# A change to a kernel

A Trainium2 kernel in Tile. Each change is traced through the code before it is run; then its result is given, and at the end why.

## The inputs

From the reference program:

~~~python
kernel_name = 'mk_gnn_ffn_d2_gnn_r16_6a7632'
~~~

The reference program's inputs, by name, type and shape:

~~~text
x: float32 [3125, 256]
src: int32 [50000]
dst: int32 [50000]
L0_gnn_W: float32 [256, 512]
L0_gnn_b: float32 [256]
L0_ffn_Wg: float32 [8, 256]
L0_ffn_bg: float32 [8]
L0_ffn_W1: float32 [8, 1024, 256]
L0_ffn_b1: float32 [8, 1024]
L0_ffn_W2: float32 [8, 256, 1024]
L0_ffn_b2: float32 [8, 256]
L1_gnn_W1: float32 [256, 256]
L1_gnn_W2: float32 [256, 256]
L1_gnn_b: float32 [256]
L1_ffn_router_w: float32 [8, 256]
L1_ffn_w1: float32 [8, 256, 256]
L1_ffn_b1: float32 [8, 256]
L1_ffn_w2: float32 [8, 256, 256]
L1_ffn_b2: float32 [8, 256]
~~~

## The kernel

This version passes the check below. Parts that the changes do not touch are left out, as marked.

~~~python
from contextlib import ExitStack
import concourse.bass as bass
import concourse.tile as tile
from concourse import mybir
from concourse.masks import make_identity
from concourse._compat import with_exitstack
F32 = mybir.dt.float32
F16 = mybir.dt.float16
BF16 = mybir.dt.bfloat16
I32 = mybir.dt.int32
AF = mybir.ActivationFunctionType
OP = mybir.AluOpType
AX = mybir.AxisListType
P = 128
D = 256
N = 3125
T = (N + P - 1) // P
# ... lines 18 to 35 left out
HALVES = ((0, 14), (14, T))
UNITS = (4, 3)
# ... lines 38 to 40 left out
def tokens(h):
    t0, t1 = HALVES[h]
# ... lines 43 to 50 left out
GW = (T * GT + P - 1) // P
# ... lines 52 to 54 left out
BL = (E + B - 1) // B
def groups(n, size, first=0):
    return [(a, min(a + size, n)) for a in range(first, n, size)]
def run(steps):
    while True:
        try:
            next(steps)
        except StopIteration as end:
            return end.value
# ... lines 64 to 70 left out
def gnn_ffn_kernel(ctx: ExitStack, tc: tile.TileContext, x, src_a, src_d, dst_d, dst_row,
# ... lines 72 to 75 left out
    const = ctx.enter_context(tc.tile_pool(name="const", bufs=1))
    keep = ctx.enter_context(tc.tile_pool(name="keep", bufs=1))
    small = ctx.enter_context(tc.tile_pool(name="small", bufs=2))
    psum = ctx.enter_context(tc.tile_pool(name="psum", bufs=2, space=PSUM))
    dram = ctx.enter_context(tc.tile_pool(name="dram", bufs=1, space=bass.MemoryType.DRAM))
    def bank(shape, dtype, tag, bufs=2):
        return psum.tile(shape, dtype, tag=tag, name=tag, bufs=bufs)
# ... lines 83 to 85 left out
    in_order.enter_context(tc.manual_schedule(engines=ENGINES))
# ... lines 87 to 89 left out
    for a, b in groups(T - 1, 6):
# ... lines 91 to 122 left out
    nf = (BL + P - 1) // P
    fi = keep.tile([P, nf], I32)
# ... lines 125 to 128 left out
    before = const.tile([P, NE, NE], BF16)
# ... lines 130 to 153 left out
    fconst = of_first.enter_context(tc.tile_pool(name="fconst", bufs=1, side="right", reuse_waits="tile"))
# ... lines 155 to 166 left out
    nc.scalar.dma_start(out=fi[:, :nf - 1], in_=bass.AP(tensor=dst_row.tensor, offset=dst_row.offset,
                                                        ap=[[B, P], [B * P, nf - 1]]))
    nc.scalar.dma_start(out=fi[:BL - (nf - 1) * P, nf - 1:],
                        in_=bass.AP(tensor=dst_row.tensor, offset=dst_row.offset + (nf - 1) * B * P,
                                    ap=[[B, BL - (nf - 1) * P], [1, 1]]))
# ... lines 172 to 184 left out
    def clear_steps(ytab):
# ... lines 186 to 188 left out
        for a, b in groups(whole, 8):
# ... lines 190 to 193 left out
    def tables(h, layer, by_place=False, adds=False):
        rows = (FIXED[h] + XS * SX if by_place else HALVES[h][1] - HALVES[h][0]) * P
        return (dram.tile([rows, D], F32, name=f"xtab{layer}{h}{int(by_place)}"),
                dram.tile([2 * tokens(h), D], F32, name=f"ytab{layer}{h}") if not adds else None)
    tabs1 = [tables(h, 1) for h in range(2)]
# ... lines 199 to 218 left out
    def gate_products(pool):
        WT = pool.tile([P, 2, KD, KD, P], F32, name="WT", bufs=1)
        for w, W in enumerate((gWo, gWn)):
# ... lines 222 to 229 left out
        for w, W in enumerate((gWo, gWn)):
# ... lines 231 to 264 left out
    xp = of_norm.enter_context(tc.tile_pool(name="front", bufs=1, side="right", reuse_waits="tile"))
# ... lines 266 to 271 left out
    with tc.tile_pool(name="edges", bufs=2, reuse_waits="tile") as ep:
# ... lines 273 to 275 left out
        for i, a in enumerate((src_a, dst_row)):
            def edges(first, dims):
                return bass.AP(tensor=a.tensor, offset=a.offset + first, ap=dims + [[1, P]])
# ... lines 279 to 281 left out
        clears = [c for h in range(2) for c in (clear_steps(tabs1[h][1]),)]
# ... lines 283 to 306 left out
                tiles = ep.tile([P, 2, T, GP], BF16, name="tiles", bufs=3)
# ... lines 308 to 313 left out
        parts_e = groups(CD, P)
# ... lines 315 to 332 left out
        for g in range(NG):
# ... lines 334 to 347 left out
            hot, tiles = hots.pop(g)
# ... lines 349 to 368 left out
            if g > 1 and clears and next(clears[0], 0) == 0:
                clears.pop(0)
# ... lines 371 to 393 left out
        for t in range(NG, T + 1):
            norm_x(t - 1)
            if t <= HALVES[0][1]:
# ... lines 397 to 403 left out
        assert not any(next(c, 1) is None for c in clears)
    of_norm.close()
    def norm_stats(get, tiles_, tag, mv=None):
# ... lines 407 to 409 left out
        for i, t in enumerate(tiles_):
# ... lines 411 to 450 left out
    def gate_of_own(gp, t0, t1):
        shape = [P, t1 - t0, NE]
        mine = pre[:, t0:t1]
        part = gp.tile([P, HALVES[0][1], NE], F32, name="part")[:, :t1 - t0]
# ... lines 455 to 463 left out
    def gate_of_norm(gp, t0, t1):
        shape = [P, t1 - t0, NE]
        mine = pre[:, t0:t1]
        part = gp.tile([P, HALVES[0][1], NE], F32, name="part")[:, :t1 - t0]
# ... lines 468 to 472 left out
    def store_rows(xtab, h, t0, t1, xn):
        first = HALVES[h][0]
        nc.sync.dma_start(out=xtab[(t0 - first) * P:(t1 - first) * P, :].rearrange("(t p) d -> p t d", p=P),
# ... lines 476 to 503 left out
    class Scores:
        def __init__(self, rp, h, score=None):
            n = HALVES[h][1] - HALVES[h][0]
# ... lines 507 to 517 left out
    def route(*args):
        r = Routed(adds=True)
        for _ in route_steps(r, *args):
            pass
        return r
    def route_steps(r, rp, h, pl, layer, sc=None):
        t0, t1 = HALVES[h]
# ... lines 525 to 549 left out
        if t1 == T:
            nc.vector.tensor_scalar(sel[:, n - 1, :], sel[:, n - 1, :], real, None, OP.mult)
            nc.vector.tensor_scalar(best[:, n - 1, :], best[:, n - 1, :], real, None, OP.mult)
        selb = rp.tile([P, NE, n], BF16, name="selb")
        nc.vector.tensor_copy(selb, sel.rearrange("p t e -> p e t"))
        yield
        yield
        pp = bank([P, 2, NE, n], F32, "sa", 1)
        nc.tensor.matmul(pp[:, 0], upper_b, selb, start=True, stop=True)
        nc.tensor.matmul(pp[:, 1], all_b, selb, start=True, stop=True)
        yield
        yield
        count = rp.tile([P, NE * n], F32, name="count")
        nc.vector.tensor_copy(count, pp[:, 1].rearrange("p e t -> p (e t)"))
        upto = rp.tile([P, NE, n], F32, name="upto")
        flat = upto.rearrange("p e t -> p (e t)")
        nc.vector.tensor_tensor_scan(flat, ones_f[:, 0:1].to_broadcast([P, NE * n]), count, 0.0,
                                     OP.mult, OP.add)
        yield
        ends = upto[:, :, n - 1]
# ... lines 570 to 575 stand in the diff
        nc.vector.tensor_scalar(stop, shift, room - 0.5, None, OP.add)
        nc.vector.tensor_sub(shift[:, 1:], shift[:, 1:], ends[:, :NE - 1])
        yield
        extrai = rp.tile([P, NE], I32, name="extrai")
# ... lines 580 to 585 stand in the diff
        nc.vector.tensor_tensor_scan(r.last, ones_f[:, :NE], extras, 0.0, OP.mult, OP.add)
        r.over = r.last[0:1, NE - 1:]
        yield
        away = rp.tile([P, NE], F32, name="away")
# ... lines 590 to 595 stand in the diff
        yield
# ... lines 597 to 602 stand in the diff
        nc.vector.tensor_sub(one[1], sel, best)
        r.at = keep.tile([P, 2, n], F32, tag=f"at{layer}{h}", name="at")
        for i in range(2):
            yield
            got = rp.tile([P, n, NE], F32, name="got")
            nc.vector.tensor_mul(got, one[i], place.rearrange("p e t -> p t e"))
            nc.vector.tensor_reduce(r.at[:, i, :], got, AX.X, OP.add)
        yield
        r.weight = keep.tile([P, 2, n], F32, tag=f"weight{layer}{h}", name="weight")
        if t1 == T:
            none = rp.tile([P, 1], F32, name="none")
            nc.vector.tensor_scalar(none, real, -float(1 << 15), float(1 << 15), OP.mult, OP.add)
            nc.vector.tensor_scalar(r.at[:, :, n - 1], r.at[:, :, n - 1], none, None, OP.add)
        if not r.adds:
            yield from list_steps(r, rp, h, layer, 0, FIXED[h])
        if not softmax_first:
            sc.exps()
            yield
            yield
        comb = rp.tile([P, n, NE], F32, name="comb")
# ... lines 623 to 634 left out
        if r.adds:
            yield from list_steps(r, rp, h, layer, 0, FIXED[h])
        elif layer == 1:
            r.weight_x = keep.tile([P, 2, n], F32, tag=f"weightx{h}", name="weight_x")
            nc.vector.scalar_tensor_tensor(r.weight_x, r.at, FIXED[h] * P - 0.5, r.weight, OP.is_gt, OP.mult)
        yield
    def list_steps(r, rp, h, layer, c0, c1):
        t0, t1 = HALVES[h]
# ... lines 643 to 645 left out
        nc.vector.tensor_copy(ati, r.at)
# ... lines 647 to 665 left out
        parts = [(i, a, b) for i in range(2) for a, b in groups(n, r.part)]
# ... lines 667 to 670 left out
        for i, a, b in parts:
# ... lines 672 to 686 left out
            made.append((i, a, b, lane, col))
            if len(made) == 2:
                yield
                count(*made.pop(0))
# ... lines 691 to 699 left out
        put = keep.tile([P, nl], I32, tag=f"put{layer}{h}{c0}", name="put")
        take = keep.tile([P, nl], I32, tag=f"take{layer}{h}{c0}", name="take")
# ... lines 702 to 719 left out
    def extra_sets(rp, h, r, layer):
# ... lines 721 to 725 left out
        r.expert = keep.tile([1, XS], I32, tag=f"expert{layer}{h}", name="expert")
        nc.vector.tensor_scalar(r.expert, who, float(NE - 1), None, OP.min)
        for _ in list_steps(r, rp, h, layer, FIXED[h], FIXED[h] + XS * SX):
            pass
    def score_steps(sp, h, t0, t1, pl, Wt, xtab, also=None, kept=None, queue=nc.sync):
        first = HALVES[h][0]
        mv = norm_stats(lambda t: X[:, t, :], list(range(t0, t1)), "x")
        yield
        xn = kept if kept is not None else sp.tile([P, 5 if t1 - t0 > 1 else 1, D], F32, name="xn5" if t1 - t0 > 1 else "xn1")
# ... lines 735 to 740 left out
        for a, b in groups(t1 - t0, 2):
# ... lines 742 to 749 left out
            for i in range(a, b):
                for k in range(KD):
                    nc.tensor.matmul(pl[:, t0 + i - first, :], hT[:, i - a, k, :], Wt[:, k, :],
                                     start=(k == 0), stop=(k == KD - 1))
        if kept is None:
            queue.dma_start(out=xtab[(t0 - first) * P:(t1 - first) * P, :].rearrange("(t p) d -> p t d", p=P),
# ... lines 756 to 781 left out
    def experts(fp, sets, routed, tabs, weights, nh, act, beside=(), fresh=False, loaded=None, now=None,
# ... lines 783 to 788 left out
        at = [0, 0]
# ... lines 790 to 796 left out
        def expert(k):
# ... lines 798 to 800 left out
            if (h, x) not in who:
                mine = [i for g, _, i in sets if g == h and i is not None]
                _, regs = nc.values_load_multi_w_load_instructions(
# ... lines 804 to 811 left out
        for k, (h, e, x) in enumerate(sets):
            c, n = units(k)
            if routed[h].by_place:
                loads.append((k, h, c, n))
            else:
                gathers += [(k, h, c + j) for j in range(n)]
        def take(most, ahead=3):
            while loads and loads[0][0] < len(turned) + ahead and routed[loads[0][1]].done:
                k, h, c, n = loads.pop(0)
# ... lines 821 to 823 left out
            while most and gathers and routed[gathers[0][1]].done and at[0] < at[1] + 8:
                k, h, c = gathers.pop(0)
# ... lines 826 to 829 left out
                taken.setdefault(k, []).append(g)
                at[0] += 1
                most -= 1
        def turn(k):
            if k < len(sets):
# ... lines 835 to 844 left out
                if not routed[sets[k][0]].by_place:
                    at[1] += n
        with tc.manual_schedule(engines=ENGINES):
            if nh == 2:
                turned[0] = fp.tile([P, KD, max(UNITS) * P], F32, name="xs", bufs=1)
                first = fp.tile([P, nh, max(UNITS) * P], F32, name="hid", bufs=2)
# ... lines 851 to 857 left out
            for k, (h, e, x) in enumerate(sets):
                if now is not None:
                    now[0] = k
                c0, n = units(k)
                w1, bt, w2, b2t = loaded[k]
                hid = first if nh == 2 and k == 0 else fp.tile([P, nh, max(UNITS) * P], F32, name="hid",
# ... lines 864 to 906 left out
            for b in beside:
                for _ in b:
                    pass
    def results(fp, h, ytab, t0, t1, bufs=2):
        first = HALVES[h][0]
        y2 = fp.tile([P, 2, 2, D], F32, name="y2", bufs=bufs)
        whole = min(t1, T - 1)
        if whole > t0:
            nc.sync.dma_start(out=y2[:, :whole - t0],
                              in_=ytab[2 * (t0 - first) * P:2 * (whole - first) * P, :]
                              .rearrange("(t p i) d -> p t i d", p=P, i=2))
        if t1 == T:
            nc.sync.dma_start(out=y2[:LAST, T - 1 - t0],
                              in_=ytab[2 * (T - 1 - first) * P:, :].rearrange("(p i) d -> p i d", i=2))
        return y2
    def combine(h, weight, y2, t0, t):
        n = P if t < T - 1 else LAST
        i0 = t - HALVES[h][0]
        for i in range(2):
            nc.vector.scalar_tensor_tensor(X[:n, t, :], y2[:n, t - t0, i, :], weight[:n, i, i0:i0 + 1],
                                           X[:n, t, :], OP.mult, OP.add)
    def combine_all(fp, h, r, ytab, over):
        for t0, t1 in groups(HALVES[h][1], 2, HALVES[h][0]):
            y2 = results(fp, h, ytab, t0, t1)
            for t in range(t0, t1):
                combine(h, r.weight_x if over else r.weight, y2, t0, t)
# ... lines 933 to 937 left out
            nc.sync.dma_start(out=out[(T - 1) * P:, :], in_=X[:LAST, T - 1, :])
    atab = dram.tile([T, P, T * P], BF16, name="atab")
    itab = dram.tile([GW * P, W], F32, name="itab")
    missed = keep.tile([1, 1], F32)
    some_in = keep.tile([P, T], F32)
    qs = keep.tile([P, GW * P, 2], BF16)
    cs = keep.tile([P, GW * P, 2], BF16)
    def windows():
        with tc.tile_pool(name="windows", bufs=1, reuse_waits="tile") as wp:
            ff = wp.tile([P, nf], F32)
            nc.vector.tensor_copy(ff, fi)
            firsti = wp.tile([P, GW, P], I32, name="w0")
            nc.gpsimd.iota(firsti, pattern=[[W, GW * P]], base=0, channel_multiplier=0)
            first = wp.tile([P, GW * P], F16)
            nc.vector.tensor_copy(first, firsti.rearrange("p g l -> p (g l)"))
            pm = bank([P, GW], F32, "sa", 1)
            nc.tensor.matmul(pm, all_b, zero_b[:, :GW], start=True, stop=False)
            less = {}
            for j in range(nf + 1):
# ... lines 957 to 962 stand in the diff
                                         stop=(j == nf and g == GW - 1))
                yield
            begin_i = wp.tile([P, GW], I32)
            begin = wp.tile([P, GW], F32)
            nc.vector.tensor_scalar(begin, pm, -1.0, 0.0, OP.add, OP.max)
            nc.vector.tensor_scalar(begin_i, begin, float(NB - 1), None, OP.min)
            win = wp.tile([P, GW, 2, P], I32)
            for g in range(GW):
                nc.gpsimd.indirect_dma_start(
                    out=win[:, g].rearrange("p i l -> p (i l)"), out_offset=None,
                    in_=wtab.rearrange("c i l -> c (i l)"),
                    in_offset=bass.IndirectOffsetOnAxis(ap=begin_i[:, g:g + 1], axis=0))
            for _ in range(12):
                yield
            group = wp.tile([P, GW], I32)
            nc.gpsimd.iota(group, pattern=[[P, GW]], base=0, channel_multiplier=1)
            q = wp.tile([P, GW, P], I32, name="w0")
            nc.vector.tensor_scalar(q, win[:, :, 0, :], P - 1, None, OP.bitwise_and)
            qf = wp.tile([P, GW, P], F32)
# ... lines 982 to 1012 left out
            for g0, g1 in groups(GW, 4):
# ... lines 1014 to 1019 left out
    def total_in(sp, into):
# ... lines 1021 to 1023 left out
        for _ in range(8):
# ... lines 1025 to 1035 left out
    def count_edges(hp, t0, t1):
# ... lines 1037 to 1050 left out
        for _ in range(4):
            yield
        for i in range(2 * t0, 2 * t1):
            t = i // 2
            make(i + 1)
            hq, hc = hots.pop(i)
            if i % 2 == 0:
                at = hp.tile([P, T, P], BF16, name="at")
            g0 = i % 2 * n
            for g in range(0, n, 4):
# ... lines 1061 to 1063 left out
                nc.scalar.copy(at[:, :, W * (g0 + g):W * (g0 + g + 4)].rearrange("p i (g w) -> p i g w", w=W),
                               pa.rearrange("p g i w -> p i g w"))
                yield
            if i % 2:
                nc.scalar.dma_start(out=atab[t], in_=at.rearrange("p i d -> p (i d)"))
    weights1 = (fW1, fb1, fW2, fb2)
    weights2 = (mw1, mb1, mw2, mb2)
    tabs2 = [tables(h, 2, not h) for h in range(2)]
    placed = tabs1[0][1]
# ... lines 1073 to 1076 left out
    with tc.tile_pool(name="ffn", bufs=2, reuse_waits="tile") as fp:
        n = HALVES[0][1]
        others = list(range(n, T))
        of_edges = ExitStack()
        eb = of_edges.enter_context(tc.tile_pool(name="edge_rows", bufs=8, reuse_waits="tile"))
        er = {}
        gp_route = ExitStack()
        with tc.tile_pool(name="gnn", bufs=2, reuse_waits="tile") as gp:
# ... lines 1085 to 1095 left out
            def finish(t0, t1):
# ... lines 1097 to 1100 left out
                store_rows(tabs1[0][0], 0, t0, t1, xn)
                gate_of_norm(gp, t0, t1)
            def ranked(t0, t1):
                for _ in sc.ranked(t0, t1):
                    pass
            rp = gp_route.enter_context(tc.tile_pool(name="route", bufs=1, reuse_waits="tile"))
# ... lines 1107 to 1124 left out
            for _ in range(4):
                plus_own(others.pop(0), True)
# ... lines 1127 to 1130 left out
            for _ in range(2):
                plus_own(others.pop(0), True)
# ... lines 1133 to 1145 left out
            for i, _ in enumerate(route_steps(routed1[0], rp, 0, None, 1, sc)):
                if routed1[0].done or i in OWN_AT:
                    while others:
                        plus_own(others.pop(0), True)
# ... lines 1150 to 1153 left out
        def first_layer_rest():
            with tc.tile_pool(name="gnn_b", bufs=2, reuse_waits="tile") as gp:
                spans = groups(T, 4, n)
                z = {}
                for t0, t1 in spans:
# ... lines 1159 to 1167 left out
                    if t0 == n:
                        for _ in range(4):
                            yield
                for t0, t1 in spans[:2]:
# ... lines 1172 to 1174 left out
                for _ in range(9):
# ... lines 1176 to 1182 left out
                for t0, t1 in spans:
# ... lines 1184 to 1197 left out
                        yield
                    gate_of_norm(gp, t0, t1)
                    store_rows(tabs1[1][0], 1, t0, t1, xn)
                    yield
        def beside_first():
            yield from first_layer_rest()
            of_edges.close()
            with tc.tile_pool(name="route", bufs=1, reuse_waits="tile") as rp:
                sc = Scores(rp, 1, pre[:, n:])
                yield from sc.ranked(0, T - n)
                yield from route_steps(routed1[1], rp, 1, None, 1, sc)
            yield from windows()
            with tc.tile_pool(name="onehots", bufs=2, reuse_waits="tile") as hp:
                yield from total_in(hp, into)
                clears = [c for table in (tabs2[0][0], tabs2[0][1], tabs2[1][1]) for c in (clear_steps(table),)]
                for i, _ in enumerate(count_edges(hp, 0, T)):
                    if i % 10 == 9 and clears and next(clears[0], 0) == 0:
                        clears.pop(0)
                    yield
# ... lines 1217 to 1233 stand in the diff
                    combine(h, routed1[h].weight, y2, t0, t)
                    yield
                mv = stats[:, t0:t1, :]
                for i in range(t1 - t0):
                    st = small.tile([P, 6], F32, tag="st", name="st", bufs=4)
                    nc.vector.bn_stats(st, X[:, t0 + i, :])
                    nc.vector.bn_aggr(mv[:, i, :], st)
                nc.scalar.activation(mv[:, :, 1], mv[:, :, 1], AF.Sqrt, bias=eps)
                yield
                yield
                scale = small.tile([P, 5], F32, name="scale")
                nc.vector.reciprocal(mv[:, :, 1], mv[:, :, 1])
                nc.vector.tensor_mul(scale[:, :t1 - t0], mv[:, :, 1], deg[:, t0:t1])
                lines = []
                for t in range(t0, t1):
                    line = cp.tile([P, D], F32, name="line")
                    nc.vector.tensor_scalar(line, X[:, t, :], mv[:, t - t0, 0:1], scale[:, t - t0:t - t0 + 1],
                                            OP.subtract, OP.mult)
                    nc.scalar.copy(parts[:, t, 0, :], line)
                    lines.append(line)
                yield
                yield
                rests = []
                for t in range(t0, t1):
                    rest = cp.tile([P, D], F32, name="rest")
                    nc.vector.tensor_sub(rest, lines[t - t0], parts[:, t, 0, :])
                    nc.scalar.copy(parts[:, t, 1, :], rest)
                    rests.append(rest)
                yield
                yield
# ... lines 1264 to 1270 stand in the diff
        unfit = keep.tile([1, 1], F32)
        nc.vector.tensor_add(unfit, routed1[0].over, routed1[1].over)
        nc.vector.tensor_add(unfit, unfit, missed)
        unfit_i = keep.tile([1, 1], I32)
        nc.vector.tensor_copy(unfit_i, unfit)
    def dense_steps(gp, t, s, feat, some, emb, sq):
        both = gp.tile([P, 2, D], F32, name="both", bufs=2)
        nc.vector.scalar_tensor_tensor(both[:, 0, :], s, deg[:, t:t + 1], feat, OP.mult, OP.add)
        nc.vector.scalar_tensor_tensor(both[:, 1, :], s, deg[:, t:t + 1], feat, OP.mult, OP.mult)
        yield
        yield
        pt = bank([P, 2 * KD, P], F32, "tr")
        for k in range(2 * KD):
            nc.tensor.transpose(pt[:, k, :], both[:, k // KD, (k % KD) * P:(k % KD + 1) * P], ident)
        hT = gp.tile([P, 2 * KD, P], F32, name="hT4", bufs=2)
        nc.scalar.copy(hT, pt)
        yield
        yield
        po = bank([P, D], F32, "y")
# ... lines 1290 to 1302 left out
        yield
        yield
        nc.vector.tensor_scalar(sq[:, :n], sq[:, :n], 1e-12, None, OP.max)
        nc.vector.reciprocal(sq[:, :n], sq[:, :n])
        for t in range(t0, t1):
            nc.vector.scalar_tensor_tensor(X[:, t, :], emb[:, t - t0, :], sq[:, t - t0, :],
                                           X[:, t, :], OP.mult, OP.add)
    def plus_normed(t, xn):
        nc.gpsimd.tensor_add(X[:, t, :], X[:, t, :], xn)
    spares = []
    def spare_rows(pool):
        spares.clear()
        for h in range(2):
            each = pool.tile([P, FIXED[h] + XS * SX], I32, name=f"spare{h}", bufs=1)
            base = HALVES[1 - h][0] * P
            nc.gpsimd.iota(each[:, :FIXED[h]].rearrange("p (e u) -> p e u", e=NE), pattern=[[0, NE], [P, UNITS[h]]],
                           base=base, channel_multiplier=1)
            nc.gpsimd.iota(each[:, FIXED[h]:].rearrange("p (e u) -> p e u", e=XS), pattern=[[0, XS], [P, SX]],
                           base=base, channel_multiplier=1)
            spares.append(each)
# ... lines 1323 to 1344 stand in the diff
            def finish_steps(t, s):
                t0, t1 = next(g for g in spans if g[0] <= t < g[1])
                if t == t0:
                    state["emb"] = gp.tile([P, 5, D], F32, name="emb", bufs=1)
                    state["sq"] = gp.tile([P, 5, 1], F32, name="sq", bufs=2)
                feat = gp.tile([P, D], F32, name="feat", bufs=2)
                normed(feat, X[:, t, :], stats, t)
                i = t - t0
                yield from dense_steps(gp, t, s, feat, some_in[:, t:t + 1], state["emb"][:, i, :],
                                       state["sq"][:, i, :])
                if t < t1 - 1:
                    return
                yield from unit_steps(state["emb"], state["sq"], t0, t1)
                h = int(t0 >= HALVES[1][0])
                if t0 == HALVES[h][0]:
                    state["pl"] = bank([P, HALVES[h][1] - t0, NE], F32, "sb", 1)
                queue = nc.scalar if t1 < T else nc.sync
                xn = yield from score_steps(sp, h, t0, t1, state["pl"], rWt, tabs2[h][0], plus_normed,
                                            state["kept"][:, t0:t1, :] if h == 0 else None, queue)
                if h == 1:
                    due.append((t0, t1, xn))
                if h == 0 and t1 == HALVES[0][1]:
                    with tc.tile_pool(name="route2", bufs=1, reuse_waits="tile") as rp:
                        run(route_steps(routed2[0], rp, 0, state["pl"], 2))
                    state["place"] = gp.tile([P, 2, t1], I32, name="place")
            due = []
            def place_steps(rp, t0, t1, xn):
                a, n = t0 - HALVES[1][0], t1 - t0
                room = float(UNITS[1] * P)
                if a == 0:
                    state["scores"] = Scores(keep, 1)
                    state["next"] = gp.tile([P, NE], F32, name="next")
                    nc.vector.tensor_scalar(state["next"], iota_f[:, :NE], room, None, OP.mult)
                sc = state["scores"]
                nc.vector.tensor_copy(sc.score[:, a:a + n], state["pl"][:, a:a + n, :])
# ... lines 1380 to 1398 left out
                for i in range(n):
                    nc.vector.tensor_add(place[:, :, i], pp[:, 0, :, i], state["next"])
                    nc.vector.tensor_add(state["next"], state["next"], pp[:, 1, :, i])
# ... lines 1402 to 1412 left out
                    nc.vector.tensor_reduce(to[:, i, :], got, AX.X, OP.add)
                if t1 == T:
                    none = rp.tile([P, 1], F32, name="none")
                    nc.vector.tensor_scalar(none, real, -float(1 << 15), float(1 << 15), OP.mult, OP.add)
                    nc.vector.tensor_scalar(to[:, :, n - 1], to[:, :, n - 1], none, None, OP.add)
                toi = gp.tile([P, 2, 5], I32, name="toi", bufs=2)
                nc.vector.tensor_copy(toi[:, :, :n], to)
                for t in range(n):
                    yield
                    for i in range(2):
                        alone(nc.gpsimd.indirect_dma_start(
                            out=placed, in_=xn[:, t, :], in_offset=None,
                            out_offset=bass.IndirectOffsetOnAxis(ap=toi[:, i, t:t + 1], axis=0),
                            bounds_check=FIXED[1] * P - 1, oob_is_err=False), placed, True)
            def dispatch(t0, t1):
                place = state["place"][:, :, t0:t1]
                tc.keep_in_program_order(nc.vector.tensor_copy(place, routed2[0].at[:, :, t0:t1]))
                for t in range(t0, t1):
                    for i in range(2):
                        alone(nc.gpsimd.indirect_dma_start(
# ... lines 1433 to 1439 stand in the diff
                for i, (a, b) in enumerate(batch):
                    for t in range(a, b):
                        if t >= 8:
                            load(t)
                    tag = ("big", "big", "sa", "sb")[i if n == 0 else (n - 1) % 3]
                    sums[a] = bank([P, 2, D], F32, tag, 2 if tag == "big" else 1)
# ... lines 1446 to 1452 stand in the diff
                    for i in range(i0, i1):
                        for a, b in some:
                            for t in range(a, b):
                                for k in range(3):
                                    nc.tensor.matmul(sums[a][:, t - a, :], at[t][:, i, :],
                                                     parts[:, i, k, :], start=False,
                                                     stop=(i == T - 1 and k == 2 and t == b - 1))
                for a, b in batch:
                    for t in range(a, b):
                        if t == T - 1:
                            last = sums[a][:, 0, :]
                            continue
                        run(finish_steps(t, sums[a][:, t - a, :]))
                        if due and t < T - 2:
                            with tc.tile_pool(name="place", bufs=1, reuse_waits="tile") as rp:
                                run(place_steps(rp, *due.pop()))
                        first = 2 * (t - HALVES[1][0])
                        if 0 <= first < HALVES[0][1]:
                            dispatch(first, first + 2)
        aheads.close()
        fp = aheads.enter_context(tc.tile_pool(name="ffn2", bufs=3, side="right", reuse_waits="tile"))
        def beside_third():
            yield from finish_steps(T - 1, last)
            with tc.tile_pool(name="place", bufs=1, reuse_waits="tile") as rp:
# ... lines 1477 to 1479 left out
            with tc.tile_pool(name="route3", bufs=1, reuse_waits="tile") as rp:
                yield from route_steps(routed2[1], rp, 1, None, 2, state["scores"])
        def one_result(pool, t0, t1, i):
            first = HALVES[1][0]
            y1 = pool.tile([P, t1 - t0, D], F32, name=f"result{i}_{t0}")
            whole = min(t1, T - 1)
            ytab = tabs2[1][1]
            dmas = [nc.sync.dma_start(out=y1[:, :whole - t0],
                                      in_=ytab[2 * (t0 - first) * P:2 * (whole - first) * P, :]
                                      .rearrange("(t p i) d -> p t i d", p=P, i=2)[:, :, i, :])]
            if t1 == T:
                dmas.append(nc.sync.dma_start(out=y1[:LAST, T - 1 - t0],
                                              in_=ytab[2 * (T - 1 - first) * P:, :]
                                              .rearrange("(p i) d -> p i d", i=2)[:, i, :]))
            return y1, dmas
        def beside_fourth():
            while now2[0] <= NE:
                yield
            pools.append(lasts.enter_context(tc.tile_pool(name="last", bufs=1, reuse_waits="tile")))
            with tc.tile_pool(name="behind", bufs=1, reuse_waits="tile") as zp:
                spans = groups(HALVES[0][1], 2)
                ahead = []
                for k in range(NE + 1, 2 * NE):
                    while now2[0] < k:
# ... lines 1504 to 1510 stand in the diff
                            for dma in y1s[-1][1]:
                                tc.add_to_no_dep_group("first results", dma.ins)
                    yield
                    for t0, t1, y2 in due_now:
                        for t in range(t0, t1):
                            combine(0, routed2[0].weight, y2, t0, t)
                            yield
                        store(t0, t1)
                        yield
                assert not spans and not ahead
        now2, y1s, pools, lasts = [0], [], [], ExitStack()
        last_spans = groups(T, 3, HALVES[1][0])
        experts(fp, fixed(0) + fixed(1), routed2, [tabs2[0], (placed, tabs2[1][1])], weights2, KD, AF.Gelu,
                [beside_third(), beside_fourth()], now=now2, apart="first results")
        over = small.tile([1, 1], F32, name="over2")
        nc.vector.tensor_add(over, routed2[0].over, routed2[1].over)
        over_i = small.tile([1, 1], I32, name="over_i")
        nc.vector.tensor_copy(over_i, over)
        with tc.manual_schedule(engines=ENGINES):
            for i in range(2):
                if i:
                    y1s = [one_result(pools[0], t0, t1, 1) for t0, t1 in last_spans]
                for (t0, t1), (y1, _) in zip(last_spans, y1s):
                    for t in range(t0, t1):
                        n, c = P if t < T - 1 else LAST, t - HALVES[1][0]
# ... lines 1536 to 1541 left out
        aheads.close()
# ... lines 1543 to 1546 left out
        with fits.Else():
            with tc.tile_pool(name="ffn2", bufs=3, reuse_waits="tile") as fp:
                spare_rows(fp)
                routed2[1].by_place = False
                for h in range(2):
                    routed2[h].adds = True
                    with tc.tile_pool(name="route4", bufs=1, reuse_waits="tile") as rp:
                        extra_sets(rp, h, routed2[h], 2)
                    experts(fp, extras_of(h), routed2, tabs2, weights2, KD, AF.Gelu)
    def to_the_end_by_edges():
        with tc.tile_pool(name="ffn", bufs=2, reuse_waits="tile") as fp:
            combine_all(cp, 1, routed1[1], tabs1[1][1], False)
            for h in range(2):
                with tc.tile_pool(name="route4", bufs=1, reuse_waits="tile") as rp:
                    extra_sets(rp, h, routed1[h], 1)
                experts(fp, extras_of(h), routed1, tabs1, weights1, HC, AF.Relu, fresh=True)
                combine_all(cp, h, routed1[h], tabs1[h][1], True)
        with tc.tile_pool(name="sorted", bufs=1) as op:
# ... lines 1565 to 1567 left out
            with tc.tile_pool(name="sort", bufs=1) as sp:
                def work(tag, dtype, n=CD):
                    return sp.tile([P, KC], dtype, tag=tag, name=tag)[:, :n]
                def sort_steps():
# ... lines 1572 to 1579 left out
                    for a, b in groups(CD, 4 * GC):
# ... lines 1581 to 1587 left out
                    run, step, turn = cnt, 1, ["f1", "f2"]
                    while step < CD:
                        nxt = work(turn[0], F32)[:T]
                        turn.reverse()
                        nc.vector.tensor_copy(nxt[:, :step], run[:, :step])
                        nc.vector.tensor_add(nxt[:, step:], run[:, step:], run[:, :CD - step])
                        run = nxt
                        step *= 2
                    full = sp.tile([T, 1], F32)
                    nc.vector.tensor_scalar(full, run[:, CD - 1:CD], float(P - 1), None, OP.add)
# ... lines 1598 to 1604 left out
                    first = sp.tile([T, 1], F32)
                    nc.vector.tensor_copy(first, pfirst)
                    end = sp.tile([T, 1], F32)
                    nc.vector.tensor_add(end, first, used)
# ... lines 1609 to 1614 left out
                    nc.vector.tensor_scalar(start, first, float(P), 1.0, OP.mult, OP.add)
                    base = work("f3", F32)[:T]
                    nc.vector.tensor_sub(base, run, cnt)
                    nc.vector.tensor_scalar(base, base, start, None, OP.add)
                    place = work("f4", F32)
                    for i, (a, b) in enumerate(groups(CD, GC)):
# ... lines 1621 to 1667 left out
                    nc.vector.tensor_scalar(got2, got2, 2, None, OP.arith_shift_right)
                    nc.vector.tensor_scalar(local, got2, -1.0, None, OP.add)
                sort_steps()
            with tc.tile_pool(name="gnn2", bufs=1) as gp:
                feat = gp.tile([P, T, D], F32)
                table = dram.tile([N, D + 1], F32)
                for t0, t1 in groups(T, 5):
                    mv = norm_stats(lambda t: X[:, t, :], list(range(t0, t1)), "x")
                    for t in range(t0, t1):
                        normed(feat[:, t, :], X[:, t, :], mv, t - t0)
                        line = gp.tile([P, D + 1], F32, name="line", bufs=2)
                        nc.vector.memset(line[:, D:], 1.0)
                        nc.vector.tensor_scalar(line[:, :D], feat[:, t, :], deg[:, t:t + 1], None, OP.mult)
                        n = P if t < T - 1 else LAST
                        nc.sync.dma_start(out=table[t * P:t * P + n, :], in_=line[:n, :])
                acc = gp.tile([P, T, D + 1], F32)
                nc.vector.memset(acc, 0.0)
                GK = 16
                for k0, k1 in groups(NK, GK):
                    _, at = nc.values_load_multi_w_load_instructions(
# ... lines 1688 to 1694 stand in the diff
                        to = gp.tile([P, P], F32, bufs=4)
                        nc.vector.tensor_scalar(to, iota_f[:, :P], local[:, k:k + 1], None, OP.is_equal)
                        ps = bank([P, D + 1], F32, "y" if k % 2 else "big")
                        nc.tensor.matmul(ps, to, g, start=True, stop=True)
                        into = acc[:, bass.ds(at[k - k0], 1), :]
                        nc.vector.tensor_add(into, into, ps[:, None, :])
                for t0, t1 in groups(T, 5):
                    emb = gp.tile([P, 5, D], F32, name="emb", bufs=2)
                    sq = gp.tile([P, 5, 1], F32, name="sq", bufs=2)
                    some = gp.tile([P, 5, 1], F32, name="some", bufs=2)
                    nc.vector.tensor_scalar(some[:, :t1 - t0], acc[:, t0:t1, D:], 0.5, None, OP.is_gt)
                    for t in range(t0, t1):
                        i = t - t0
                        run(dense_steps(gp, t, acc[:, t, :D], feat[:, t, :], some[:, i, :], emb[:, i, :],
                                        sq[:, i, :]))
                    run(unit_steps(emb, sq, t0, t1))
        tabs2 = [tables(h, 2, adds=True) for h in range(2)]
        with tc.tile_pool(name="spares", bufs=1, reuse_waits="tile") as pool:
            spare_rows(pool)
            routed2 = []
            for h, (a, b) in enumerate(HALVES):
                with tc.tile_pool(name="score2", bufs=2, reuse_waits="tile") as sp, tc.tile_pool(name="route2", bufs=1, reuse_waits="tile") as rp:
                    pl = bank([P, b - a, NE], F32, "sb", 1)
                    for t0, t1 in groups(b, 5, a):
                        run(score_steps(sp, h, t0, t1, pl, rWt, tabs2[h][0], plus_normed))
                        store(t0, t1)
                    routed2.append(route(rp, h, pl, 2))
                    extra_sets(rp, h, routed2[h], 2)
            with tc.tile_pool(name="ffn2", bufs=3, reuse_waits="tile") as fp:
                for h in range(2):
                    experts(fp, fixed(h) + extras_of(h), routed2, tabs2, weights2, KD, AF.Gelu)
# ... lines 1726 to 1759 left out
def kernel(**inputs):
# ... lines 1761 to 1765 left out
    for name, a in _layout({k: np.asarray(v) for k, v in inputs.items()}).items():
        a = np.ascontiguousarray(a)
        arrays[f"in_{name}"] = a
        args.append(nc.dram_tensor(f"in_{name}", a.shape, mybir.dt.from_np(a.dtype), kind="ExternalInput").ap())
    args.append(nc.dram_tensor("out", [N, D], F32, kind="ExternalOutput").ap())
# ... lines 1771 to 1773 left out
    return r.results[0]["out"]
~~~

## The check

Each version is built for the chip and then run in the instruction-level simulator with its race detector on. The run must end, and the outputs must be finite and agree with the reference within bounds. A version can fail by a data race, a semaphore race, a deadlock, NaN or inf, wrong values, a read of memory that it has not written, or a refusal by the build. The simulator fills memory that was never written with NaN and refuses most reads of bytes that still belong to an earlier tile. Tile gives a tile its slot at its first write; tiles of one tag take their slots in the order in which the code first writes them, while other ready work may be reordered; a deadlock over slots is found when the kernel is built. The race detector takes semaphore waits and drains, with what follows from them, as order. Queue order serves between TensorE's matmuls and transposes, except in the row-tile case below; on another engine it does not order a compute instruction's write after an earlier compute instruction's read, whatever the distance. It also counts as data races, when nothing orders them, two engines on one PSUM bank and 32-partition quadrant, reads included; two matmuls from different row tiles of one tiling mode into one bank and quadrant; and two Pool instructions in which different Q7 cores both read or both write the same 16 partitions, the cores being counted from each operand's start partition. A wait on an engine's compute instruction covers its earlier compute instructions. Most reads of SBUF or PSUM bytes last written under another tensor's name are refused, padding included.

## Change 1, to the kernel above

~~~diff
--- before.py
+++ after.py
@@ -570,6 +570,8 @@
         many = rp.tile([P, NE], F32, name="many")
         nc.vector.tensor_copy(many[:, 0:1], ends[:, 0:1])
         nc.vector.tensor_sub(many[:, 1:], ends[:, 1:], ends[:, :NE - 1])
+        if layer == 2:
+            yield
         shift = rp.tile([P, NE], F32, name="shift")
         nc.vector.tensor_scalar(shift, iota_f[:, :NE], room, None, OP.mult)
         stop = rp.tile([P, NE], F32, name="stop")
@@ -580,6 +582,8 @@
         nc.vector.tensor_scalar(extrai, many, -room, 0.0, OP.add, OP.max)
         nc.vector.tensor_scalar(extrai, extrai, SX * P - 1, None, OP.add)
         nc.vector.tensor_scalar(extrai, extrai, (SX * P).bit_length() - 1, None, OP.arith_shift_right)
+        if layer == 2:
+            yield
         extras = rp.tile([P, NE], F32, name="extras")
         nc.vector.tensor_copy(extras, extrai)
         r.last = keep.tile([P, NE], F32, tag=f"last{layer}{h}", name="last")
@@ -590,6 +594,8 @@
         nc.vector.tensor_sub(away, r.last, extras)
         nc.vector.tensor_scalar(away, away, float(SX * P), FIXED[h] * P - 0.5, OP.mult, OP.add)
         nc.vector.tensor_sub(away, away, stop)
+        if layer == 2:
+            yield
         place = rp.tile([P, NE, n], F32, name="place")
         nc.vector.tensor_sub(place.rearrange("p e t -> p (e t)"), flat, count)
         nc.vector.tensor_add(place, place, pp[:, 0])
@@ -597,6 +603,8 @@
         nc.vector.tensor_add(place, place, shift[:, :, None].to_broadcast([P, NE, n]))
         past = rp.tile([P, NE, n], F32, name="past")
         nc.vector.tensor_tensor(past, place, stop[:, :, None].to_broadcast([P, NE, n]), OP.is_gt)
+        if layer == 2:
+            yield
         nc.vector.tensor_mul(past, past, away[:, :, None].to_broadcast([P, NE, n]))
         nc.vector.tensor_add(place, place, past)
         one = [best, rp.tile([P, n, NE], F32, name="second")]
@@ -957,6 +965,9 @@
                 if j < nf:
                     less[j] = wp.tile([P, GW * P], BF16, name="less", bufs=3)
                     nc.vector.tensor_scalar(less[j], first, ff[:, j:j + 1], None, OP.is_gt)
+                if j == nf:
+                    for _ in range(3):
+                        yield
                 if j:
                     for g in range(GW):
                         nc.tensor.matmul(pm[:, g:g + 1], less[j - 1][:, g * P:(g + 1) * P], ones_b, start=False,
@@ -1217,17 +1228,27 @@
                 for c in clears:
                     for _ in c:
                         pass
+            ap = ctx.enter_context(tc.tile_pool(name="first", bufs=2, side="right", reuse_waits="tile"))
             while now[0] <= NE:
                 yield
             yield from combine_and_split(0)
+            for t in range(2):
+                at[t] = ap.tile([P, T, P], BF16, name="at0")
+                nc.sync.dma_start(out=at[t].rearrange("p i d -> p (i d)"), in_=atab[t])
+                for _ in range(4):
+                    yield
         of_first.close()
         kp = ctx.enter_context(tc.tile_pool(name="parts", bufs=1, side="right", reuse_waits="tile"))
         cp = ctx.enter_context(tc.tile_pool(name="comb1", bufs=2, side="right", reuse_waits="tile"))
         stats = kp.tile([P, T, 2], F32)
         parts = kp.tile([P, T, 3, D], BF16)
         def combine_and_split(h):
-            for t0, t1 in groups(HALVES[h][1], 2, HALVES[h][0]):
-                y2 = results(cp, h, tabs1[h][1], t0, t1)
+            spans = groups(HALVES[h][1], 2, HALVES[h][0])
+            ahead = []
+            for g, (t0, t1) in enumerate(spans):
+                for a, b in spans[g + len(ahead):g + 2]:
+                    ahead.append(results(cp, h, tabs1[h][1], a, b))
+                y2 = ahead.pop(0)
                 for _ in range(4):
                     yield
                 for t in range(t0, t1):
@@ -1264,7 +1285,7 @@
                 for t in range(t0, t1):
                     nc.gpsimd.tensor_sub(parts[:, t, 2, :], rests[t - t0], parts[:, t, 1, :])
                 yield
-        now = [0]
+        now, at = [0], {}
         experts(fp, fixed(0) + fixed(1), routed1, tabs1, weights1, HC, AF.Relu, [beside_first()],
                 loaded=loaded1, now=now)
         in_order.close()
@@ -1323,22 +1344,22 @@
     def to_the_end():
         routed2 = [Routed(True, 3), Routed(True, by_expert=True)]
         aheads = ExitStack()
-        ap = aheads.enter_context(tc.tile_pool(name="ahead", bufs=6, side="right", reuse_waits="tile"))
+        ap = aheads.enter_context(tc.tile_pool(name="ahead", bufs=4, side="right", reuse_waits="tile"))
         finishing = ExitStack()
         gp = finishing.enter_context(tc.tile_pool(name="prod", bufs=1, reuse_waits="tile"))
         sp = finishing.enter_context(tc.tile_pool(name="score2", bufs=1, reuse_waits="tile"))
         with tc.tile_pool(name="ahead2", bufs=2, reuse_waits="tile") as ap2:
-            at = {}
             def load(t):
-                if t % 8 < 6:
+                if t % 8 < 2:
+                    at[t] = at[t % 8]
+                elif t % 8 < 6:
                     at[t] = ap.tile([P, T, P], BF16, name="at")
                 else:
                     at[t] = ap2.tile([P, T, P], BF16, name="at2")
                 nc.sync.dma_start(out=at[t].rearrange("p i d -> p (i d)"), in_=atab[t])
-            for t in range(8):
+            for t in range(2, 8):
                 if t == 6:
-                    for _ in combine_and_split(1):
-                        pass
+                    run(combine_and_split(1))
                 load(t)
             spans = [g for a, b in HALVES for g in groups(b, 5, a)]
             state = {}
@@ -1433,7 +1454,7 @@
                             out=tabs2[0][0], in_=state["kept"][:, t, :], in_offset=None,
                             out_offset=bass.IndirectOffsetOnAxis(ap=place[:, i, t - t0:t - t0 + 1], axis=0)),
                             tabs2[0][0])
-            state["kept"] = gp.tile([P, HALVES[0][1], D], F32, name="kept")
+            state["kept"] = ap2.tile([P, HALVES[0][1], D], F32, name="kept", bufs=1)
             pairs = groups(T, 2)
             for n, batch in enumerate([pairs[:4]] + [[p] for p in pairs[4:]]):
                 sums = {}
@@ -1446,7 +1467,7 @@
                     nc.tensor.matmul(sums[a].rearrange("p t d -> p (t d)"), all_b, zero_b,
                                      start=True, stop=False)
                 if n == 0:
-                    turns = [(HALVES[0], batch[:3]), (HALVES[0], batch[3:]), (HALVES[1], batch)]
+                    turns = [(HALVES[0], [pair]) for pair in batch] + [(HALVES[1], batch)]
                 else:
                     turns = [((0, T), batch)]
                 for (i0, i1), some in turns:
@@ -1504,7 +1525,7 @@
                         yield
                     due_now, ahead = ahead, []
                     for t0, t1 in [spans.pop(0) for _ in range(min(len(spans), 2 if k == NE + 1 else 1))]:
-                        ahead.append((t0, t1, results(zp, 0, tabs2[0][1], t0, t1, 4)))
+                        ahead.append((t0, t1, results(zp, 0, tabs2[0][1], t0, t1, 3)))
                     if k == 2 * NE - 1:
                         for t0, t1 in last_spans:
                             y1s.append(one_result(pools[0], t0, t1, 0))
@@ -1688,7 +1709,7 @@
                         dtile[0:1, k0:k1], engines=[mybir.EngineType.DVE], min_val=0, max_val=T - 1,
                         skip_runtime_bounds_check_because="a count of tiles, held to T - 1")
                     for k in range(k0, k1):
-                        g = gp.tile([P, D + 1], F32, bufs=12)
+                        g = gp.tile([P, D + 1], F32, bufs=11)
                         nc.gpsimd.indirect_dma_start(
                             out=g, out_offset=None, in_=table,
                             in_offset=bass.IndirectOffsetOnAxis(ap=idx[:, k:k + 1], axis=0))
~~~

### Trace

1. The diff, hunk by hunk.
 - `route_steps`: four `if layer == 2: yield` lines. No buffer changes.
 - `windows`: three extra yields at `j == nf`, while `pm` (PSUM tag "sa") and `less` are live.
 - `beside_first`: opens pool "first" (right side, bufs=2), then loads `at[0]`, `at[1]` from `atab` on the sync queue.
 - `combine_and_split`: loads `y2` one group ahead.
 - `now, at = [0], {}`: the dictionary moves to the outer function.
 - `to_the_end`: "ahead" has 4 slots instead of 6. `load` reuses `at[t % 8]` for residues 0 and 1, and the first loads run over `range(2, 8)`.
 - `kept` moves from `gp` to `ap2` with bufs=1.
 - `turns` for batch 0 goes pair by pair.
 - `y2` in `zp` has 3 buffers instead of 4.
 - `g` in the by-edges path has 11 buffers instead of 12.

2. Yields in `route_steps`. With layer 1 nothing changes, so `OWN_AT` indices hold. In layer 2, half 0 goes through `run(...)`, where yields only advance the loop. Half 1 goes through `beside_third`, interleaved with `experts`. Could another user take "sa" between the write of `pp` and its last read `nc.vector.tensor_add(place, place, pp[:, 0])`? `pp` already lives across two yields after the matmuls, one after the scan, and more up to `place`. The printed users of "sa" are `pp`, `pm` and `sums`; `sums` are finished before `experts` and `pm` belongs to layer 1. No printed line puts a new first write of "sa" into the gap.
   Could four yields make `routed[1].done` too late? `take` guards both lists with `routed[...].done`, and half 0's sets come first in `fixed(0) + fixed(1)`. The lines that schedule the steps are left out, so the exact slack is not shown.

3. Yields in `windows`. `less[nf - 1]` is made at j = nf - 1 and read at j = nf. With three buffers and one new tile per trip, no new `less` is made during the pause. `pm` was already open across nf yields. The matmul with `stop=(j == nf and g == GW - 1)` still follows. Closed.

4. Pool "first". `beside_first` is a generator, so its body runs inside `experts`, after `of_first.close()` and after `kp` and `cp` were opened on the right. The right stack is therefore parts, comb1, first. "ahead" goes on top and is closed by `aheads.close()`, then "ffn2" goes on top; `ctx` closes "first" before `cp`. The stack order holds. The onehots pool has left its `with` by then.

5. Who writes `at0`? `nc.sync.dma_start(out=at[t].rearrange(...), in_=atab[t])` writes all 25 x 128 bf16 of each partition, 6400 bytes. `atab[t]` is stored by `nc.scalar.dma_start(out=atab[t], ...)` in `count_edges(hp, 0, T)`, which is exhausted by the `for` before this point. `atab` is a tile, so the store-to-load dependency is tracked and becomes a wait on the store's semaphore. The Trainium skill's DMA page makes the completion semaphore the order between two DMAs, so the load sees landed bytes. No NaN source here.

6. Name binding of `at`. `beside_first` only subscripts `at`, as do `load` and the matmul line in `to_the_end`, so they bind to the outer dictionary. `count_edges` and `to_the_end_by_edges` assign their own local `at`. The dictionary is created before `experts` starts the generator. Closed.

7. `load` by hand. t = 2..5 take the four "ahead" slots; t = 6, 7 take "ahead2". t = 8: `at[8] = at[0]`, then a DMA over the same tile. Readers of `at[0]` are batch 0's matmuls, `at[t][:, i, :]`, emitted before batch 1 begins; Tile records them as accessors, so the overwrite waits. t = 10 needs slot 0 of "ahead", last read as `at[2]` in batch 0. t = 16 and t = 24 reuse `at[0]`, after the matmuls of t = 8 and t = 16. Each pair of residues comes back only after four pairs, so no slot is wanted while a later reader still needs it.

8. `combine_and_split`. Half 0 has 7 spans. g = 0: slice `spans[0:2]` loads two, pops one. g = 1: one left, slice `spans[2:3]`. g = 6: one left, slice `spans[7:8]` is empty, the last pops. Half 1 has 6 spans, the last (24, 25), where `whole > t0` is 24 > 24, so only the LAST rows load and `combine` reads only `LAST`. Does a third `y2` find a slot with bufs=2? At g = 1 the readers of span 0 are already emitted, so it waits on them and no later instruction. Could span 1 read `ytab` too early? It is emitted behind `while now[0] <= NE`, together with span 0, whose read already covered the same tracked table. Closed.

9. `kept` in `ap2`. It holds 14 x 256 fp32, 14336 bytes. Readers: `score_steps` for h = 0, `dispatch`, and `plus_normed`. The last `dispatch` comes at t = 20, `first = 12`, inside the batch loop and so inside the "ahead2" block. `finish_steps(T - 1, last)` has h = 1 and passes None. No printed reader follows the close; the scatters that read it are accessors that its release waits for.

10. `turns`. Batch 0 now runs i = 0..13 for each of four pairs, then i = 14..24 for all. Every (t, i, k) product still appears once: 8 x 25 x 3. All use `start=False` after the zero matmul over the whole [P, 2, D] bank, and the stop comes at i = 24. On the Trainium skill's PSUM page a later matmul without `first_mm` adds where the bit is set. Each pair's sum is its own bank, so the reordering is harmless.

11. `zp` with 3 buffers. At k = NE + 1 two are loaded; at NE + 2 one more while two are due: three live. At NE + 3 one is due and one loads into a slot whose `combine` calls are already emitted. Three suffice.

12. Space. In the edge loop, 2 + 4 tiles replace 6, and `kept` merely changes pool. Under "ffn2" 12800 bytes of "first" stay while 14336 of `kept` leave, and `zp` gives back 4096. In the by-edges branch 12800 are added and `g` returns 1056; the total cannot be formed from the printed lines. "first" also lies beside the first experts, but opens after the windows and onehots pools are gone.

13. Weighing. No printed line shows a race or an unwritten read. The riskiest new access is the repeated DMA into `at[0]` at t = 8, closed by the tracked reads of the same tile. What remains is unseen: the space of the by-edges branch and the step count before half 1's second-layer sets. The forecast is that the version passes.

Verdict before the run: it passes the check (chance of passing: 82 in 100).

### Result

The version passed the check. It also gave the right result on a Trainium2 chip.

## Why change 1 passed

A near version deadlocked:

~~~text
DeadlockException: Deadlock detected!
Tile at0_6974 (needed by I-6975, InstDMACopy from kernel.py::1360) is waiting for a slot of tag 'at0' (without tag= or offset=, a tile's tag is its name) of pool 'first' (bufs=2); all of that tag's slots are held by at0_5801, at0_5817.
Tile at2_8923 (needed by I-8924, InstDMACopy from kernel.py::1360) is waiting for a slot of tag 'at2' (without tag= or offset=, a tile's tag is its name) of pool 'ahead2' (bufs=2); all of that tag's slots are held by at2_7885, at2_7887.
[cut]
~~~

From that version to this one:

~~~diff
--- before.py
+++ after.py
@@ -1230,5 +1230,4 @@
                         pass
             ap = ctx.enter_context(tc.tile_pool(name="first", bufs=2, side="right", reuse_waits="tile"))
-            first_pool.append(ap)
             while now[0] <= NE:
                 yield
@@ -1287,5 +1286,5 @@
                     nc.gpsimd.tensor_sub(parts[:, t, 2, :], rests[t - t0], parts[:, t, 1, :])
                 yield
-        now, at, first_pool = [0], {}, []
+        now, at = [0], {}
         experts(fp, fixed(0) + fixed(1), routed1, tabs1, weights1, HC, AF.Relu, [beside_first()],
                 loaded=loaded1, now=now)
@@ -1353,5 +1352,5 @@
             def load(t):
                 if t % 8 < 2:
-                    at[t] = first_pool[0].tile([P, T, P], BF16, name="at0")
+                    at[t] = at[t % 8]
                 elif t % 8 < 6:
                     at[t] = ap.tile([P, T, P], BF16, name="at")
~~~

The break could most easily have come at the first load that reuses the early tiles. `beside_first` fills both "at0" slots inside `experts`; `to_the_end` consumes them and at t = 8 loads again. Here `at[t] = at[t % 8]` names the tile that already holds the slot, so no slot is requested. The DMA over it is ordered behind the batch 0 matmuls by the tracked accesses to that tile.

The near version wrote `at[t] = first_pool[0].tile([P, T, P], BF16, name="at0")`. Its message says at0_6974 waits for a slot of 'at0' (bufs=2), held by at0_5801 and at0_5817. By the code, the first is t = 8 and the holders are t = 0 and 1. The second entry fits the knock-on: at2_7885 and at2_7887 are likely t = 14 and 15, and at2_8923 t = 22, so tags first filled inside `to_the_end` did turn over once.

That a new tile needs a free slot comes from the message. Why the holders were not freed is not named. Likely `to_the_end` is traced under a conditional, whose contents are scheduled as one unit, and tiles first written before it and used inside it are released only after it; the call is left out.

The trace in hindsight. The forecast was right. Step 7 decided it: `at[8] = at[0]`, then a DMA over the same tile, waiting on tracked readers. It did not set this against asking pool "first" for a new slot, nor ask whether a tile filled before `to_the_end` can be released inside it, so it closed the risk for this version without naming the fault that the reuse avoids. One statement in step 2 is false: `sums` are not all finished before `experts`. The last batch has n = 9, so `(n - 1) % 3` is 2 and its tag is "sa"; `last` is a view of that bank and is read by `finish_steps(T - 1, last)` in `beside_third`, inside `experts`. The conclusion of step 2 stands, because that read comes before half 1's `route_steps` in the same generator. The other steps hold. The result settles the doubts in steps 2 and 12: the added yields did not starve half 1's layer 2 sets, and the pools fitted. Those two steps rested on left-out lines: the step schedule in `experts` and the by-edges space total.

To carry over. When tiles are filled early and consumed in a later section, check whether the later code overwrites the same tile or asks its pool for another slot; in the second case, if the early tiles hold all of that tag's slots, one of them must be releasable where the request is made.
